# A change to a kernel

A Trainium2 kernel in raw Bass. Each change is traced through the code before it is run; then its result is given, and at the end why.

## The inputs

The reference program's inputs, by name, type and shape:

~~~text
L0_attn_x: float32 [8, 512, 128]
L0_attn_Wg: float32 [128, 128]
L0_attn_bg: float32 [128]
L0_attn_Wi: float32 [128, 128]
L0_attn_bi: float32 [128]
L0_attn_A: float32 [128]
L0_attn_Bp: float32 [128]
L0_attn_Cp: float32 [128]
L0_attn_Dp: float32 [128]
L0_attn_gamma: float32 [128]
L0_attn_beta: float32 [128]
L0_attn_Wfg: float32 [128, 128]
L0_attn_bfg: float32 [128]
L0_attn_Wfu: float32 [128, 128]
L0_attn_bfu: float32 [128]
L0_attn_Wfd: float32 [128, 128]
L0_attn_bfd: float32 [128]
L0_attn_Wo: float32 [128, 128]
L0_attn_bo: float32 [128]
L0_ffn_Wg: float32 [128, 12]
L0_ffn_Wup: float32 [12, 128, 512]
L0_ffn_bup: float32 [12, 512]
L0_ffn_Wdown: float32 [12, 512, 128]
L0_ffn_bdown: float32 [12, 128]
~~~

## The kernel

This version passes the check below. Parts that the changes do not touch are left out, as marked.

~~~python
from contextlib import ExitStack
import concourse.bass as bass
from concourse import mybir
F32 = mybir.dt.float32
BF16 = mybir.dt.bfloat16
F16 = mybir.dt.float16
U32 = mybir.dt.uint32
I32 = mybir.dt.int32
ALU = mybir.AluOpType
ACT = mybir.ActivationFunctionType
AX = mybir.AxisListType
P = 128
D = 128
HID = 512
C = HID // P
E = 12
EX = E + 1
K = 3
T = 4096
NH = 2
NT = T // P // NH
NQ = NT // 4
NTL = (K * NT * P + E * (P - 1)) // P
NG = (NTL + 3) // 4
GA = -((E * (P - 1) - K * NT * P * 3 // 4) // P) // 4
# ... lines 26 to 32 stand in the diff
NYS = 6
NROW = 7
RSQRT_SEED = float(0x5F3759DF)
R2, R1, R0 = 0.375145406, -3.335914569, 5.001549558
COUNTS = "worked out on the chip from counts of at most a half's tokens"
NPH = 4
TILES = [(n, n % 2, k) for n in range(NPH) for k in range(NTL)]
NI = len(TILES)
def size(g):
    return min(4, NTL - 4 * g)
# ... lines 43 to 74 left out
]
TABLES_A = [("V", "A0", 0), ("V", "A1", 1), ("V", "A2", 2)]
# ... lines 77 to 85 stand in the diff
        for x in engines:
            slots[x][i].append((kind, h, q, p))
    def tables(a, b, h, p):
        for engines, kind, at in TABLES_A:
            put(engines, a + at, kind, h, 0, p)
        for engines, kind, at in TABLES_B:
# ... lines 92 to 94 left out
    for engines, kind, q in FIRST:
        put(engines, -1, kind, 0, q, 0)
    for engines, kind, at in BIAS:
        put(engines, at, kind, 0, 0, 0)
    for q in range(NQ):
        for engines, kind, at in ROUTE:
            put(engines, ROUTE_AT[q] + at, kind, 1, q, 0)
    tables(*TABLES_AT[0], 1, 0)
    for n in (1, 2):
        h = n - 1
        for q in range(NQ):
            put("G", NTL * n + max(0, CHAIN[-1][2][NQ - 1] - NTL), "Y", h, q, 0)
        for q in range(NQ):
            for engines, kind, at in CHAIN:
                put(engines, NTL * n + at[q], kind, h, q, 1)
        tables(*(NTL * n + at for at in TABLES_AT[n]), h, 1)
# ... lines 111 to 116 stand in the diff
READ = {("A2", 1): 2, ("A3", 0): 3, ("A5", 1): 2}
def downs(i):
    return [i - 2, i - 1, i] if i == NI - 1 else [i - 2] if i >= 2 else []
def next_group(i):
    n, _, k = TILES[i]
    if k == (2 if n else 3):
# ... lines 123 to 128 stand in the diff
def firsts(i):
    n, _, k = TILES[i]
# ... lines 131 to 135 left out
def ring():
    used, last = {}, {}
    free, now, n = [0] * 4, -1, 0
    def take(step, count):
        nonlocal n
        for u in range(count):
            b = min(range(4), key=lambda x: (free[x], (x - n) % 4))
            used.setdefault(step, []).append((4 + b, last.get(b)))
            last[b] = (step, u)
            free[b] = now + READ.get((step[0], u), 1)
            n = b + 1
    take(("B", 0, 0, 0), 1)
    for i in range(-1, NI):
        now = i
        if i >= 0:
            for n0, j in firsts(i)[0] + firsts(i)[1]:
                take(("X", NG * n0, j, 0), 1)
# ... lines 153 to 159 stand in the diff
    def __init__(self, sem):
        self.sem, self.n = sem, 0
    def on(self, i):
        i.then_inc(self.sem, 1)
        self.n += 1
        return self.n
def macaron_kernel(nc, a, out):
    with ExitStack() as ctx:
        def sb(name, shape, dt=F32):
            return ctx.enter_context(nc.sbuf_tensor(name, shape, dt))
        def sem(name):
            return ctx.enter_context(nc.semaphore(name))
        psum = [ctx.enter_context(nc.psum_tensor(f"ps{i}", [P, 512], F32)) for i in range(8)]
# ... lines 173 to 176 left out
        yk = nc.dram_tensor("yk", [K * NT * P, D], F32, kind="Internal").ap()
        WU = [sb(f"WU{i}", [P, HID]) for i in range(NW)]
        WD = sb("WD", [P, E, HID])
        BU = sb("BU", [P, E * C])
        BD = sb("BD", [P, E * D])
        X = sb("X", [P, NH * NT, D])
        XN = [sb(f"XN{h}", [P, NT, DX[h]]) for h in range(NH)]
# ... lines 184 to 188 left out
        ident = sb("ident", [P, P])
        LT = sb("LT", [P, P], BF16)
        ones = sb("ones", [P, P], BF16)
        ioei, ioe = sb("ioei", [P, EX], I32), sb("ioe", [P, EX])
        capi, cap = sb("capi", [P, EX], I32), sb("cap", [P, EX])
# ... lines 194 to 199 stand in the diff
        st16, mv16 = sb("st16", [P, NT, 6]), sb("mv16", [P, NT, 2])
        v16, nr16, na16, nb16 = (sb(n, [P, NT]) for n in ("v16", "nr16", "na16", "nb16"))
# ... lines 202 to 205 left out
        PI, PM = sb("PI", [P, NT, K], I32), sb("PM", [P, NT, K], I32)
        PF, TF = sb("PF", [P, NT, K]), sb("TF", [P, NT, K])
        SG = sb("SG", [P, NTL], U32)
# ... lines 209 to 215 stand in the diff
        bor = [sb(f"bor{i}", [1, D]) for i in range(3)]
        bob = [sb(f"bob{i}", [1, D], BF16) for i in range(3)]
        BO3 = sb("BO3", [3, D], BF16)
        wfdT, wfo = sb("wfdT", [P, D]), sb("wfo", [P, D])
        sT, tg, ag = ([sb(f"{n}{c}", [P, 512]) for c in range(NQ)] for n in ("sT", "tg", "ag"))
# ... lines 221 to 232 left out
        V = [sb(f"V{h}", [P, NT, 8]) for h in range(NH)]
        dV, eV = sb("dV", [P, NT, K]), sb("eV", [P, NT, K])
        sV, rV = sb("sV", [P, NT]), sb("rV", [P, NT])
        WK = [sb(f"WK{h}", [P, NT, K]) for h in range(NH)]
        SX = [sb(f"SX{h}", [P, K, NT], U32) for h in range(NH)]
        RC = [sb(f"RC{h}", [P, 2, E]) for h in range(NH)]
        cnt, nte, end, base, dlt = (sb(n, [P, EX]) for n in ("cnt", "nte", "end", "base", "dlt"))
# ... lines 240 to 244 left out
        EF = [sb(f"EF{n}", [P, NTL]) for n in range(NPH)]
# ... lines 246 to 265 stand in the diff
        s_xn, s_tp, s_te, s_lg, s_m, s_ct, s_sx, s_taba, s_tab, s_dV, s_eV, s_sy, s_ep = (sem(n) for n in (
            "s_xn", "s_tp", "s_te", "s_lg", "s_m", "s_ct", "s_sx", "s_taba", "s_tab", "s_dV", "s_eV", "s_sy", "s_ep"))
        s_l0, s_xd, s_xn0, s_m0, s_ct0, s_sl0, s_end, s_tab0, s_tf, s_oh, s_ot, s_to, s_inv, s_sg = (sem(n) for n in (
            "s_l0", "s_xd", "s_xn0", "s_m0", "s_ct0", "s_sl0", "s_end", "s_tab0", "s_tf", "s_oh", "s_ot", "s_to", "s_inv",
            "s_sg"))
        s_x0, s_x1 = ([sem(f"{n}{j}") for j in range(4)] for n in ("s_x0", "s_x1"))
        s_xp0, s_xh0 = sem("s_xp0"), sem("s_xh0")
        s_xg = [sem(f"s_xg{i}") for i in range(NXL)]
        s_sc = [[sem(f"s_sc{h}{x}") for x in "ab"] for h in range(NH)]
        s_pad = [sem(f"s_pad{h}") for h in range(NH)]
        s_w = [sem(f"s_w{i}") for i in range(NW)]
        s_xl = [sem(f"s_xl{i}") for i in range(NXL)]
        s_xp, s_xh, s_row, s_up, s_h, s_dn, s_Y = (sem(n) for n in (
            "s_xp", "s_xh", "s_row", "s_up", "s_h", "s_dn", "s_Y"))
        s_ys, s_yk = ([sem(f"{n}{i}") for i in range(NYS)] for n in ("s_ys", "s_yk"))
        s_yg = [sem(f"s_yg{t}") for t in range(NT)]
        s_cb = [sem(f"s_cb{q}") for q in range(NQ)]
        s_l1, s_l2, s_n1, s_t1, s_e1, s_g2, s_i2, s_a2, s_c1, s_du, s_c2, s_t3, s_l3, s_n3 = (sem(n) for n in (
# ... lines 284 to 291 stand in the diff
        WDf = WD[:, :, :].rearrange("p e n -> p (e n)")
        def drained(use):
            (kind, h, q, p), u = use
            r, c = 4 * (2 * p + h) + q + 1, 4 * h + q + 1
            return {"T": (s_te, r), "L": (s_m, r), "K": (s_sx, r - NQ), "KB": (s_sl0, 1), "I": (s_sg, 1), "A1": (s_e1, c), "A2": ((s_a2, c), (s_c1, 2 * c - 1))[u % 2],
                    "A3": (s_n3, c), "A4": (s_e4, c), "A5": ((s_a5, s_u5)[u % 2], c), "A7": (s_X, c), "W0": (s_wt, 1), "W1": (s_wb, 2),
                    "X": (s_xh, h - h // NG) if h % NG else (s_xh0, 4 * (h // NG) + q + 1), "B": (s_bu, 1)}[kind]
# ... lines 299 to 306 left out
        def stored(m):
            if m < 3 * NG:
                return s_ys[m % NYS], 16 * (m // NYS + 1)
            return s_yk[m % NYS], 16 * sum(size(x % NG) for x in range(3 * NG, m + 1) if x % NYS == m % NYS)
# ... lines 311 to 316 left out
        def _(e):
            w_at, pad_at = {}, {}
            def load_x(q):
                e.dma_start(X[:, 4 * q:4 * q + 4, :], xv[:, 4 * q:4 * q + 4, :]).then_inc(s_x[q], 16)
            load_x(0)
            e.dma_start(wgate[:], a["ffn_Wg"]).then_inc(s_wg, 16)
# ... lines 323 to 329 stand in the diff
            e.dma_start(BD[:], a["ffn_bdown"].rearrange("(o e) d -> o (e d)", o=1).to_broadcast([P, E * D])
                        ).then_inc(s_bd, 16)
            e.wait_ge(s_cst, 1)
            e.dma_start(xn0[0:1, :], pad[0:1, 0:D]).then_inc(s_xn0, 16)
            for q in range(NQ):
                e.wait_ge(*((s_xd, q + 1) if q < NQ - 1 else (s_xn, 1)))
                e.dma_start(xn0[1:1 + NT * P, :].rearrange("(t p) d -> p t d", p=P)[:, 4 * q:4 * q + 4, :],
                            XN[0][:, 4 * q:4 * q + 4, 0:D]).then_inc(s_xn0, 16)
            for q in range(NQ, NH * NQ):
                load_x(q)
            for n in vec:
                e.dma_start(vec[n][:], a["attn_" + n].rearrange("(p o) -> p o", o=1)).then_inc(s_v, 16)
            for n in wat:
                e.dma_start(wat[n][:], a["attn_" + n]).then_inc(s_v, 16)
            e.wait_ge(s_cst, 1)
            for h in range(NH):
                e.dma_start(xs[h][E * CAP:ROWS, :], pad[:, 0:DX[h]]).then_inc(s_pad[h], 16)
# ... lines 347 to 359 left out
            def load_rows(m):
                n, g = m // NG, m % NG
                h = n % 2
                e.wait_ge(*tables_of(n, g))
                at = table(e, eR[n], g, ROWS - P)
                if g == 0:
                    e.wait_ge(*scattered(h, 0, n))
                if g == GA:
                    e.wait_ge(*scattered(h, NQ - 1, n))
                    e.wait_ge(s_pad[h], 16 * (1 + E * ((n + 1) // 2)))
                if m >= NXL:
                    e.wait_ge(s_xp, m - NXL + 1)
                if m >= 3 * NG + NXL:
                    e.wait_ge(s_row, g - NXL + 1)
                for j in range(size(g)):
                    e.dma_start(xl[m % NXL][:, j, 0:DX[h]], xs[h][bass.ds(at[j], P), :]
                                ).then_inc(s_xl[m % NXL] if g else s_x1[j], 16)
            def pads(h, x, p):
                n = 2 * p + h
                if x % 2 == 0:
                    e.wait_ge(s_ep, n)
                    _, at = nc.values_load_multi_w_load_instructions(
# ... lines 382 to 385 left out
                if p and h:
                    e.wait_ge(s_xp, NG * (h + 1))
                for j in (0, 1):
                    e.dma_start(xs[h][bass.ds(pad_at[2 * (x % 2) + j], P), :], pad[:, 0:DX[h]]).then_inc(s_pad[h], 16)
            def bias3():
# ... lines 391 to 396 stand in the diff
                    for t in range(NT):
                        e.wait_ge(s_yg[t], 16 * K)
                e.wait_ge(s_Y, NTL * n + 4 * g + size(g))
                e.dma_start(ys[n % 2].rearrange("(j p) d -> p j d", p=P)[:, 4 * g:4 * g + size(g), :],
                            Ys[m % NYS][:, 0:size(g), :]).then_inc(s_ys[m % NYS], 16)
            def store(g, a=0, b=4):
                e.dma_start(ov[:, 4 * g + a:4 * g + b, :], X[:, 4 * g + a:4 * g + b, :]).then_inc(s_out, 16)
            for i in range(4):
                load_w(i)
            for i, (n, h, k) in enumerate(TILES):
# ... lines 407 to 411 left out
                for q in range(2):
                    if n == 3 and k == FINAL_AT[4 * q + 3] + 4:
# ... lines 414 to 433 stand in the diff
            store(4)
            e.wait_ge(s_fin, 4)
            store(5)
            e.wait_ge(s_fe, 2)
            store(6)
            e.wait_ge(s_fin, 5)
            store(7)
            e.wait_ge(s_fin, 6)
            store(3, 0, 3)
            e.wait_ge(s_fin, 7)
            store(3, 3, 4)
            e.wait_ge(s_out, 16 * (NH * NQ + 1))
        @block.gpsimd
        def _(e):
# ... lines 448 to 450 left out
            e.affine_select(out=ident[:], in_=ident[:], compare_op=ALU.not_equal, fill=1.0, base=0, pattern=[[-1, P]],
                            channel_multiplier=1).then_inc(s_id, 1)
# ... lines 453 to 459 left out
            e.iota(toki[:], [[P, NT]], base=0, channel_multiplier=1).then_inc(s_iota, 1)
            po.on(e.memset(LT[:], 1.0))
            e.wait_ge(s_pool, po.n)
            po.on(e.affine_select(out=LT[:], in_=LT[:], compare_op=ALU.is_gt, fill=0.0, base=0, pattern=[[1, P]],
# ... lines 464 to 469 stand in the diff
                ge0[:], iotl[0:1, 0:4].rearrange("p (i o) -> p i o", o=1).to_broadcast([1, 4, E]),
                end[0:1, 0:E].rearrange("p (o e) -> p o e", o=1).to_broadcast([1, 4, E]), ALU.subtract))
# ... lines 472 to 538 left out
            for i in range(NTL, NI):
                for kind, h, q, p in SLOTS["G"][i]:
# ... lines 541 to 543 left out
                    elif kind == "Y":
                        for t in range(4 * q, 4 * q + 4):
# ... lines 546 to 552 stand in the diff
                scatter_y(3 * NTL + x)
            while got < K * NT:
# ... lines 555 to 557 left out
        def _(e):
            wd_at = {}
            def bank(step, u=0):
                b, before = USED[step][u]
                if before:
                    e.wait_ge(*drained(before))
                return psum[b]
            def turn4(ps, src):
                for j in range(4):
                    i = e.transpose(ps[:, j * P:(j + 1) * P], src[j], ident[:])
# ... lines 568 to 573 stand in the diff
                    e.wait_ge(*((s_xd, r) if r < NQ else (s_xn, r - 3)))
                    turn4(bank(step), xrq).then_inc(s_tp, 1)
                elif kind == "L":
                    e.wait_ge(s_te, r)
                    lg = bank(step)
# ... lines 579 to 581 left out
                elif kind == "KB":
# ... lines 583 to 588 left out
                    e.matmul(ct[:, NT * E:(NT + 1) * E], ones[:], MC16[:, :, NT - 1], start=True, stop=True,
                             skip_group_check=True).then_inc(s_ct0, 1)
# ... lines 591 to 599 left out
                elif kind == "K":
# ... lines 601 to 606 left out
                    e.matmul(ct[:, 4 * E:5 * E], ones[:], MC[q][:, :, 3], start=True, stop=True,
                             skip_group_check=True).then_inc(s_ct, 1)
# ... lines 609 to 621 left out
                elif kind == "A5":
                    e.wait_ge(s_e4, c)
                    e.matmul(bank(step)[:], wat["Wfg"][:], sT[q][:], start=True, stop=True).then_inc(s_g5, 1)
                    e.matmul(bank(step, 1)[:], wat["Wfu"][:], sT[q][:], start=True, stop=True).then_inc(s_i5, 1)
                elif kind == "W0":
                    e.transpose(bank(step)[:, 0:D], wat["Wfd"][:], ident[:]).then_inc(s_wp, 1)
                elif kind == "W1":
# ... lines 629 to 631 left out
                    e.matmul(wo[0:1, D:2 * D], vec["bfd"][:, 0:1], wat["Wo"][:], start=True, stop=True,
                             skip_group_check=True).then_inc(s_wo, 1)
                elif kind == "A7":
                    e.wait_ge(s_u5, c)
                    e.wait_ge(s_wb, 2)
                    e.wait_ge(s_b3, 48)
                    po = bank(step)
                    e.matmul(po[:, :].rearrange("p (t d) -> p t d", d=D), ones[0:3, :],
                             BO3[:, :].rearrange("p (o d) -> p o d", o=1).to_broadcast([3, 4, D]), start=True, stop=True)
                    for j in range(4):
# ... lines 642 to 647 stand in the diff
                e.wait_ge(*landed(m))
                for j in range(size(g)):
                    i = e.transpose(ps[:, j * P:(j + 1) * P], xl[m % NXL][:, j, 0:D], ident[:])
# ... lines 651 to 654 left out
            def turn_first(n, j):
# ... lines 656 to 658 left out
                e.transpose(ps[:, 0:P], xl[m % NXL][:, j, 0:D], ident[:]).then_inc(s_xp0 if j < 3 else s_xp, 1)
# ... lines 660 to 666 left out
            def up(i):
                n, h, k = TILES[i]
                m, j = NG * n + k // 4, k % 4
                e.wait_ge(s_w[i % NW], 16 * (i // NW + 1))
                e.wait_ge(*((s_xh, m - n) if k >= 4 else (s_xh0, 4 * n + j + 1)))
                if i >= 2:
# ... lines 673 to 679 stand in the diff
                r = wd_at.pop((NG * n + k // 4, k % 4))
                e.wait_ge(s_h, i + 1)
                if i >= 2:
                    e.wait_ge(s_Y, i - 1)
                for c in range(C):
                    x = e.matmul(YB[i % 2][:, 0:D], hT[i % 3][:, c * P:(c + 1) * P], WDf[:, bass.ds(r + c * P, P)],
# ... lines 686 to 692 stand in the diff
            warm(26)
            for step in SLOTS["P"][-1]:
# ... lines 695 to 698 left out
            e.wait_ge(s_wdn, 16 * E)
            e.wait_ge(s_v, 16 * (len(vec) + len(wat)))
            for i in range(NI):
# ... lines 702 to 708 left out
                if next_group(i) is not None and next_group(i) % NG:
                    turn_x(next_group(i))
                for step in SLOTS["P"][i]:
# ... lines 712 to 730 stand in the diff
                if kind == "T":
                    e.wait_ge(s_tp, r)
                    e.activation(sT[q][:], ps[0][:], ACT.Copy).then_inc(s_te, 1)
# ... lines 734 to 754 left out
                elif kind == "A1":
                    e.wait_ge(s_t1, c)
                    e.activation(sT[q][:], ps[0][:], ACT.Copy).then_inc(s_e1, 1)
                elif kind in ("A2", "A5"):
# ... lines 759 to 764 stand in the diff
                elif kind == "C2":
                    e.wait_ge(s_c1, 2 * c)
                    e.activation(ag[q][:], tg[q][:], ACT.Copy, scale=cD[:, 0:1]).then_inc(s_du, 1)
# ... lines 768 to 777 left out
                elif kind == "W0":
                    e.wait_ge(s_wp, 1)
                    e.activation(wfdT[:], ps[0][:, 0:D], ACT.Copy).then_inc(s_wt, 1)
                elif kind == "W1":
                    e.wait_ge(s_wo, 1)
                    e.wait_ge(s_wb, 1)
                    e.activation(wfo[:], ps[0][:, 0:D], ACT.Copy, scale=0.5).then_inc(s_wb, 1)
# ... lines 785 to 789 left out
                elif kind == "Z":
                    n = 2 * p + h
                    e.wait_ge(s_dV, n + 1)
                    e.activation(eV[:], dV[:], ACT.Exp).then_inc(s_eV, 1)
                    e.activation(gl[:], gl[:], ACT.Gelu)
            def turn_x(m):
                n, g = m // NG, m % NG
                w = size(g) * P
                e.wait_ge(*tables_of(n, g))
# ... lines 799 to 808 stand in the diff
                    e.wait_ge(*tables_of(n, 0))
# ... lines 810 to 819 stand in the diff
                b = b_at.pop((NG * n + k // 4, k % 4))
                e.wait_ge(s_up, i + 1)
                if i >= 3:
                    e.wait_ge(s_dn, i - 2)
# ... lines 824 to 828 left out
            e.activation(BU[:], psum[USED[("B", 0, 0, 0)][0][0]][:, 0:E * C], ACT.Copy).then_inc(s_bu, 1)
# ... lines 830 to 832 left out
            for i in range(NI):
# ... lines 834 to 841 left out
                if k == 2 and n:
                    m = NG * n - 1
                    e.wait_ge(s_Y, NTL * n)
                    e.dma_start(ys[(n - 1) % 2].rearrange("(j p) d -> p j d", p=P)[:, 4 * (NG - 1):NTL, :],
                                Ys[m % NYS][:, 0:size(NG - 1), :]).then_inc(s_ys[m % NYS], 16)
                if next_group(i) is not None and next_group(i) % NG:
                    turn_x(next_group(i))
# ... lines 849 to 864 stand in the diff
            dv = Tick(s_dv)
            bd_at = {}
            def stat(q, j, src):
                dv.on(e.bn_stats(st6[q][:, j, :], src))
# ... lines 869 to 904 left out
            def combine2(h, t):
# ... lines 906 to 919 left out
                stat(q, t % 4, X[:, NT * h + t, :])
                e.wait_ge(*((s_cb[q], h + 1) if t % 4 else (s_dv, dv.n - 1)))
# ... lines 922 to 927 stand in the diff
                ps = [psum[b] for b, _ in USED.get(step, [])]
                if kind == "N":
                    if p == 0:
                        e.wait_ge(s_x[g], 16)
# ... lines 932 to 937 left out
                elif kind == "L":
                    lg = ps[0]
# ... lines 940 to 960 left out
                    if h:
# ... lines 962 to 967 stand in the diff
                    e.wait_ge(s_ct, r - NQ)
# ... lines 969 to 997 left out
                    dv.on(e.tensor_tensor_scan(sT[q][:], vec["A"][:, 0:1].to_broadcast([P, 512]), tg[q][:], 0.0,
                                               ALU.mult, ALU.add))
                elif kind == "C3":
                    e.wait_ge(s_du, c)
                    e.wait_ge(s_dv, dv.n)
                    e.scalar_tensor_tensor(sT[q][:], sT[q][:], cB[:, 0:1], ag[q][:], ALU.mult, ALU.add).then_inc(s_c2, 1)
# ... lines 1004 to 1010 left out
                elif kind == "U5":
# ... lines 1012 to 1016 left out
                    e.scalar_tensor_tensor(tg[q][:], tg[q][:], 1.0, ag[q][:], ALU.add, ALU.mult).then_inc(s_u5, 1)
                elif kind == "A7":
                    e.wait_ge(s_p7, c)
# ... lines 1020 to 1026 stand in the diff
                    for n in range(3):
                        e.tensor_copy(bob[n][:], bor[n][:]).then_inc(s_bp, 1)
                        e.wait_ge(s_bp, 2 * n + 1)
                        if n < 2:
# ... lines 1031 to 1036 stand in the diff
                    e.tensor_scalar(cD[:], vec["Dp"][:], 0.5, None, ALU.mult)
                    dv.on(e.tensor_tensor(bc[:], vec["Bp"][:], vec["Cp"][:], ALU.mult))
                    e.wait_ge(s_dv, dv.n)
                    e.tensor_scalar(cB[:], bc[:], 0.5, None, ALU.mult).then_inc(s_ac, 1)
                elif kind in ("F0", "F1", "F2", "F3"):
                    combine(2, 4 * q + int(kind[1]))
                    if kind == "F3":
                        e.tensor_copy(gl[:], one[:, 0:1]).then_inc(s_fin, 1)
# ... lines 1045 to 1153 left out
            def first():
# ... lines 1155 to 1182 left out
                for q in range(NQ):
                    lg = psum[USED[("L", 0, q, 0)][0][0]]
# ... lines 1185 to 1252 left out
                e.tensor_copy(SG[:], psum[USED[("I", 0, 0, 0)][0][0]][:, 0:NTL]).then_inc(s_sg, 1)
# ... lines 1254 to 1274 left out
            def turn_x(m):
# ... lines 1276 to 1278 left out
                if n == 3:
                    if g:
                        e.wait_ge(*landed(m))
# ... lines 1282 to 1299 stand in the diff
                m = NG * n + k // 4
                if k % 4 == 0 and m >= NYS:
                    e.wait_ge(*stored(m - NYS))
                e.tensor_tensor(Ys[m % NYS][:, k % 4, :], YB[i % 2][:, 0:D], BD[:, bass.ds(bd_at.pop((m, k % 4)), D)],
                                ALU.add).then_inc(s_Y, 1)
# ... lines 1305 to 1315 left out
            e.memset(pad[:, DX[1] - 1:DX[1]], OUTSIDE).then_inc(s_cst, 1)
            e.wait_ge(s_iota, 1)
            e.tensor_copy(XN[1][:, :, DX[1] - 1], ytki[:])
            e.tensor_copy(ioe[:], ioei[:])
# ... lines 1320 to 1325 stand in the diff
            dv.on(e.tensor_copy(iotl[:], iotli[:]))
            first()
            e.wait_ge(s_bd, 16)
            turn_x(0)
            for i in range(NI):
# ... lines 1331 to 1334 left out
                for step in SLOTS["V"][i]:
# ... lines 1336 to 1352 stand in the diff
                    if t == 14:
                        e.wait_ge(s_dv, dv.n)
                    e.tensor_copy(gl[:], one[:, 0:1]).then_inc(s_fin, 1)
# ... lines 1356 to 1376 left out
~~~

## The check

Each version is built for the chip and then run in the instruction-level simulator with its race detector on. The run must end, and the outputs must be finite and agree with the reference within bounds. A version can fail by a data race, a semaphore race, a deadlock, NaN or inf, wrong values, a read of memory that it has not written, or a refusal by the build. The simulator fills memory that was never written with NaN and refuses most reads of bytes that still belong to an earlier tile.

## Change 1, to the kernel above

~~~diff
--- before.py
+++ after.py
@@ -26,7 +26,7 @@
 NA = 4 * GA
 CAP = NT * P + P
 ROWS = E * CAP + P
-DX = (D, D + 4)
+DX = (D, D + 7)
 OUTSIDE = 1.0e5
 NW = 6
 NXL = 3
@@ -77,9 +77,15 @@
 TABLES_B = [("V", "Z0", 0), ("A", "Z", 1), ("V", "Z1", 1), ("V", "Z2", 2), ("V", "Z3", 3), ("V", "Y0", 4), ("V", "Y1", 5),
             ("V", "Y2", 6), ("V", "Y3", 7)]
 TABLES_AT = ((34, 38), (48, 62), (50, 64))
-FETCHED = tuple(min(K * NT, 6 + (13 * k) // 25) for k in range(NTL))
-FINAL_AT = tuple(next((k + 8 for k in range(NTL - 8) if FETCHED[k] >= K * (t + 1)), NTL) for t in range(NT))
+GO = NG - 3
+NO = NTL - 4 * GO
+FETCHED = tuple(min(K * NT, 6 + (3 * k) // 5) for k in range(4 * GO))
+FINAL_AT = tuple(next((k + 12 + k // 15 for k in range(42) if FETCHED[k] >= K * (t + 1)), NTL) for t in range(NT))
 LATE = tuple(t for t in range(NT) if FINAL_AT[t] == NTL)
+HOTS = [("A", "OA", 45, 0), ("V", "OV", 46, 0), ("A", "OA", 49, 1), ("V", "OV", 50, 1), ("A", "OA", 51, 2),
+        ("V", "OV", 52, 2)]
+HOTS += [("V", "H", min(4 * GO + x + 2, NTL - 1), x) for x in range(NO)]
+HOTS += [("P", "H", min(4 * GO + x + 3, NTL - 1), x) for x in range(NO)]
 def schedule():
     slots = {x: {i: [] for i in range(-1, NI)} for x in "PAVGS"}
     def put(engines, i, kind, h, q, p):
@@ -111,6 +117,8 @@
     for t in range(NT):
         if t not in LATE:
             put("V", NTL * 3 + FINAL_AT[t], f"F{t % 4}", 0, t // 4, 1)
+    for engines, kind, at, x in HOTS:
+        put(engines, NTL * 3 + at, kind, 1, x, 2)
     return slots
 SLOTS = schedule()
 RING = {"T": 1, "L": 1, "K": 1, "KB": 1, "I": 1, "A1": 1, "A2": 2, "A3": 1, "A4": 1, "A5": 2, "A7": 1, "W0": 1, "W1": 1}
@@ -123,6 +131,8 @@
         return NG * n + 1
     if k == 1 and n:
         return NG * n
+    if n == 3 and k >= 4 * GO:
+        return {4 * GO: NG * n + NG - 2, 4 * GO + 2: NG * n + NG - 1}.get(k)
     if k and k % 4 == 0 and k // 4 + 1 < NG:
         return NG * n + k // 4 + 1
     return None
@@ -153,7 +163,8 @@
             if next_group(i) is not None and next_group(i) % NG:
                 take(("X", next_group(i), 0, 0), 1)
         for step in SLOTS["P"][i]:
-            take(step, RING[step[0]])
+            if step[0] != "H":
+                take(step, RING[step[0]])
     return used, last
 USED, LAST = ring()
 class Tick:
@@ -194,6 +205,9 @@
         ioci, ioc = sb("ioci", [P, NT], I32), sb("ioc", [P, NT])
         iotli, iotl = sb("iotli", [P, NTL], I32), sb("iotl", [P, NTL])
         toki, ytki = sb("toki", [P, NT], I32), sb("ytki", [P, NT], I32)
+        io5, qoff, tb = sb("io5", [P, 512]), sb("qoff", [P, NQ]), sb("tb", [P, NO, NQ])
+        dl, em, eqo = sb("dl", [P, NO, K]), sb("em", [P, NO, 2]), sb("eqo", [P, NO, 2])
+        wr, sl, rl = (sb(n, [P, NO]) for n in ("wr", "sl", "rl"))
         iopi, iop = sb("iopi", [P, P], I32), sb("iop", [P, P], F16)
         iotpi, iotp = sb("iotpi", [P, NTL], I32), sb("iotp", [P, NTL], F16)
         tok = sb("tok", [P, NT])
@@ -209,7 +223,7 @@
         ge0, EFf, ei0 = sb("ge0", [1, 4, E]), sb("EFf", [1, 4]), sb("ei0", [1, 4])
         eF = sb("eF", [1, 4], U32)
         EFp, eip = sb("EFp", [1, NTL]), sb("eip", [1, NTL])
-        gl = sb("gl", [P, 1])
+        gl, go = sb("gl", [P, 1]), sb("go", [P, 3])
         one = sb("one", [P, EX])
         pad = sb("pad", [P, DX[1]])
         bur = sb("bur", [E * C, P])
@@ -246,20 +260,23 @@
         eB, eD, eW, eR = ([sb(f"{x}{n}", [1, NTL], U32) for n in range(NPH)] for x in ("eB", "eD", "eW", "eR"))
         eP = [sb(f"eP{n}", [1, E], U32) for n in range(NPH)]
         xl = [sb(f"xl{i}", [P, 4, DX[1]]) for i in range(NXL)]
-        xT = [sb(f"xT{i}", [P, 512]) for i in range(2)]
+        xT = [sb(f"xT{i}", [P, 512]) for i in range(3)]
         hT = [sb(f"hT{i}", [P, HID]) for i in range(3)]
         Ys = [sb(f"Ys{i}", [P, 4, D]) for i in range(NYS)]
         eq, dk = sb("eq", [P, 4, 2]), sb("dk", [P, 4])
         row = [sb(f"row{i}", [P, 4], U32) for i in range(NROW)]
         YG = sb("YG", [P, NT, K, D])
-        YL = WD[:, :, :].rearrange("p e n -> p (e n)").rearrange("p (t k d) -> p t k d", k=K, d=D)
+        YLW = WD[:, :, :].rearrange("p e n -> p (e n)").rearrange("p (t k d) -> p t k d", k=K, d=D)
+        YL = [XN[h][:, :, :].rearrange("p t d -> p (t d)")[:, 0:4 * K * D].rearrange("p (t k d) -> p t k d", k=K, d=D)
+              for h in range(NH)] + [YLW[:, 0:4], YLW[:, 4:8]]
+        HOT = [sT, tg, ag]
         hot = YG[:, :, :, :].rearrange("p t k d -> p (t k d)").bitcast(F16)
         PO = hot[:, 0:NT * K * P].rearrange("p (t k r) -> p t k r", k=K, r=P)
         TO = hot[:, NT * K * P:NT * K * (P + NTL)].rearrange("p (t k i) -> p t k i", k=K, i=NTL)
         TE = hot[:, NT * K * (P + NTL):NT * K * (P + 2 * NTL)].rearrange("p (t k i) -> p t k i", k=K, i=NTL)
         s_x = [sem(f"s_x{i}") for i in range(NH * NQ)]
-        s_wg, s_v, s_bur, s_bor, s_b3, s_wdn, s_bd = (sem(n) for n in (
-            "s_wg", "s_v", "s_bur", "s_bor", "s_b3", "s_wdn", "s_bd"))
+        s_wg, s_v, s_bur, s_b3, s_wdn, s_bd = (sem(n) for n in (
+            "s_wg", "s_v", "s_bur", "s_b3", "s_wdn", "s_bd"))
         s_dv, s_pool = sem("s_dv"), sem("s_pool")
         s_iota, s_id, s_lt, s_cst, s_bp, s_ac, s_but, s_bu = (sem(n) for n in (
             "s_iota", "s_id", "s_lt", "s_cst", "s_bp", "s_ac", "s_but", "s_bu"))
@@ -284,8 +301,8 @@
             "s_l1", "s_l2", "s_n1", "s_t1", "s_e1", "s_g2", "s_i2", "s_a2", "s_c1", "s_du", "s_c2", "s_t3", "s_l3", "s_n3"))
         s_t4, s_e4, s_g5, s_i5, s_a5, s_u5, s_wp, s_wt, s_wo, s_wb, s_p7, s_X = (sem(n) for n in (
             "s_t4", "s_e4", "s_g5", "s_i5", "s_a5", "s_u5", "s_wp", "s_wt", "s_wo", "s_wb", "s_p7", "s_X"))
-        s_fin, s_out, s_fs, s_fp, s_fe = (sem(n) for n in ("s_fin", "s_out", "s_fs", "s_fp", "s_fe"))
-        s_fy = [sem(f"s_fy{q}") for q in range(NQ)]
+        s_fin, s_out, s_fs, s_fp, s_fe, s_zk, s_ol, s_oe, s_ho, s_hd = (sem(n) for n in (
+            "s_fin", "s_out", "s_fs", "s_fp", "s_fe", "s_zk", "s_ol", "s_oe", "s_ho", "s_hd"))
         xv = a["x"].rearrange("b s d -> (b s) d").rearrange("(t p) d -> p t d", p=P)
         ov = out.rearrange("b s d -> (b s) d").rearrange("(t p) d -> p t d", p=P)
         wup = a["ffn_Wup"].rearrange("e p n -> (e p) n")
@@ -323,7 +340,7 @@
             for q in range(1, NQ):
                 load_x(q)
             e.dma_start(bur[:], a["ffn_bup"].rearrange("e (c d) -> (e c) d", d=P)).then_inc(s_bur, 16)
-            e.dma_start(bor[0][:], a["attn_bo"].rearrange("(o d) -> o d", o=1)).then_inc(s_bor, 16)
+            e.dma_start(bor[0][:], a["attn_bo"].rearrange("(o d) -> o d", o=1)).then_inc(s_bur, 16)
             for x in range(E):
                 e.dma_start(WD[:, x, :].rearrange("p (c d) -> p c d", d=D),
                             a["ffn_Wdown"][x].rearrange("(c p) d -> p c d", p=P)).then_inc(s_wdn, 16)
@@ -391,6 +408,11 @@
                 for n in range(3):
                     e.wait_ge(s_bp, 2 * n + 1)
                     e.dma_start(BO3[n:n + 1, :], bob[n][:]).then_inc(s_b3, 16)
+            def zero_yk(x):
+                if x == 0:
+                    e.wait_ge(s_iota, 2)
+                e.dma_start(yk.rearrange("(p t k) d -> p t k d", t=NT, k=K)[:, 4 * (x // K):4 * (x // K) + 4, x % K, :],
+                            ag[NQ - 1][:].rearrange("p (t d) -> p t d", d=D)).then_inc(s_zk, 16)
             def store_y(m):
                 n, g = m // NG, m % NG
                 if n == 2 and g == 0:
@@ -414,20 +436,25 @@
                         e.wait_ge(s_fin, q + 1)
                         store(q)
                 m = NG * n + k // 4
-                if n and k % 4 == 0 and k // 4 + 2 < NG:
+                if n == 0 and k % 2 == 0 and 12 <= k < 12 + 2 * NQ * K:
+                    zero_yk((k - 12) // 2)
+                if n and k % 4 == 0 and k // 4 + 2 < NG - (n == 3):
                     load_rows(m + 2)
+                if n == 3 and k == 4 * (GO - 1) + 1:
+                    load_rows(NG * 4 - 1)
                 if i + 4 < NI:
                     load_w(i + 4)
                 if n < 3 and k % 4 == 2 and k >= 4:
                     store_y(m - 1)
                 if n + 1 < NPH and k in (NTL - 3, NTL - 2):
                     load_rows(NG * (n + 1) + k - (NTL - 3))
-            e.wait_ge(s_dn, NI)
-            for m in range(4 * NG - NYS, 4 * NG):
+            for m in range(3 * NG + GO - NYS, 3 * NG + GO):
                 e.wait_ge(*stored(m))
             for q in range(NQ):
+                if q == 2:
+                    e.wait_ge(s_dn, NI)
                 src = yk.rearrange("(p t k) d -> p t k d", t=NT, k=K)
-                e.dma_start(YL[:, 4 * q:4 * q + 4, :, :], src[:, 4 * q:4 * q + 4, :, :]).then_inc(s_fy[q], 16)
+                e.dma_start(YL[q], src[:, 4 * q:4 * q + 4, :, :]).then_inc(s_x[q], 16)
             e.wait_ge(s_fin, 3)
             store(2)
             e.wait_ge(s_fe, 1)
@@ -464,6 +491,9 @@
                                   channel_multiplier=-1))
             e.wait_ge(s_pool, po.n)
             e.memset(ones[:], 1.0).then_inc(s_lt, 1)
+            e.iota(ag[2][:].bitcast(I32).rearrange("p (j r) -> p j r", r=P), [[K, 4], [K * NT, P]], base=0,
+                   channel_multiplier=0)
+            e.memset(ag[NQ - 1][:], 0.0).then_inc(s_iota, 1)
             e.wait_ge(s_iota, 1)
             e.wait_ge(s_end, 1)
             po.on(e.tensor_tensor(
@@ -546,7 +576,8 @@
                             for k in range(K):
                                 gather_y(h, t, k)
             got = 0
-            for x in range(NTL):
+            e.wait_ge(s_zk, 16 * NQ * K)
+            for x in range(4 * GO):
                 while got < FETCHED[x]:
                     gather_y(2, got // K, got % K)
                     got += 1
@@ -568,6 +599,9 @@
                 return i
             def side(step):
                 kind, h, q, p = step
+                if kind == "H":
+                    spread(q)
+                    return
                 r, c = 4 * (2 * p + h) + q + 1, 4 * h + q + 1
                 xrq = [XN[h][:, 4 * q + j, 0:D] for j in range(4)]
                 if kind == "T":
@@ -642,6 +676,19 @@
                         i = e.matmul(po[:, j * P:(j + 1) * P], tg[q][:, j * P:(j + 1) * P], wfo[:],
                                      start=False, stop=True, skip_group_check=True)
                     i.then_inc(s_p7, 1)
+            def spread(x):
+                i = NI - NO + x
+                m, j = 3 * NG + TILES[i][2] // 4, TILES[i][2] % 4
+                if x == 0:
+                    for b in range(NQ):
+                        e.wait_ge(*drained(LAST[b]))
+                e.wait_ge(s_ho, x + 1)
+                e.wait_ge(s_Y, i + 1)
+                for q in range(NQ):
+                    for t in range(4):
+                        z = e.matmul(psum[4 + q][:, t * P:(t + 1) * P], HOT[x % 3][q][:, t * P:(t + 1) * P],
+                                     Ys[m % NYS][:, j, :], start=(x == 0), stop=True, skip_group_check=True)
+                z.then_inc(s_hd, 1)
             def turn_x(m):
                 n, g = m // NG, m % NG
                 ps = bank(("X", m, 0, 0))
@@ -673,7 +720,7 @@
                     e.wait_ge(s_h, i - 1)
                 for c in range(C):
                     x = e.matmul(HB[i % 2][:, c * P:(c + 1) * P], WU[i % NW][:, c * P:(c + 1) * P],
-                                 xT[m % 2][:, j * P:(j + 1) * P], start=True, stop=True)
+                                 xT[m % 3][:, j * P:(j + 1) * P], start=True, stop=True)
                 x.then_inc(s_up, 1)
             def down(i):
                 n, h, k = TILES[i]
@@ -686,7 +733,7 @@
                                  start=(c == 0), stop=(c == C - 1))
                 x.then_inc(s_dn, 1)
             e.wait_ge(s_id, 1)
-            e.wait_ge(s_bur, 16)
+            e.wait_ge(s_bur, 32)
             e.transpose(bank(("B", 0, 0, 0))[:, 0:E * C], bur[:], ident[0:E * C, 0:E * C]).then_inc(s_but, 1)
             e.wait_ge(s_lt, 1)
             e.wait_ge(s_wg, 16)
@@ -712,19 +759,24 @@
                     side(step)
             for x, q in enumerate((0, 2)):
                 g = NQ + q
-                e.wait_ge(*drained(LAST[x]))
-                e.matmul(psum[4 + x][:], ident[:], X[:, 4 * g:4 * g + 4, :].rearrange("p t d -> p (t d)"),
-                         start=True, stop=False)
+                e.matmul(psum[4 + q][:], ident[:], X[:, 4 * g:4 * g + 4, :].rearrange("p t d -> p (t d)"),
+                         start=False, stop=True, skip_group_check=True)
                 for k in range(K):
                     e.wait_ge(s_fs, K * x + k + 1)
-                    i = e.matmul(psum[4 + x][:].rearrange("p (t d) -> p t d", d=D), ident[:], YL[:, 4 * q:4 * q + 4, k, :],
-                                 start=False, stop=(k == K - 1))
+                    i = e.matmul(psum[4 + q][:].rearrange("p (t d) -> p t d", d=D), ident[:], YL[q][:, :, k, :],
+                                 start=False, stop=True, skip_group_check=True)
                 i.then_inc(s_fp, 1)
         @block.scalar
         def _(e):
             b_at = {}
             def side(step):
                 kind, h, q, p = step
+                if kind == "OA":
+                    w = size(GO + q)
+                    e.wait_ge(s_ol, q + 1)
+                    e.activation(dl[:, 4 * q:4 * q + w, :], dl[:, 4 * q:4 * q + w, :], ACT.Exp).then_inc(s_oe, 1)
+                    e.activation(go[:, q:q + 1], one[:, 0:1], ACT.Gelu)
+                    return
                 r, c = 4 * (2 * p + h) + q + 1, 4 * h + q + 1
                 xrq = [XN[h][:, 4 * q + j, 0:D] for j in range(4)]
                 ps = [psum[b] for b, _ in USED.get(step, [])]
@@ -759,6 +811,8 @@
                     e.wait_ge(*((s_g2, c) if kind == "A2" else (s_g5, c)))
                     half, whole = (bgh, vec["bg"]) if kind == "A2" else (bfgh, vec["bfg"])
                     e.wait_ge(s_ac, 1)
+                    if kind == "A2" and h == 0 and q == NQ - 1:
+                        e.wait_ge(s_zk, 16 * NQ * K)
                     e.activation(tg[q][:], ps[0][:], ACT.Tanh, bias=half[:, 0:1], scale=0.5)
                     e.activation(ag[q][:], ps[0][:], ACT.Identity, bias=whole[:, 0:1]).then_inc(
                         s_a2 if kind == "A2" else s_a5, 1)
@@ -799,10 +853,10 @@
                 for j, v in enumerate(table(e, eB[n], g, C * (E - 1))):
                     b_at[(m, j)] = v
                 e.wait_ge(s_xp, m + 1)
-                if m >= 2:
-                    n2, g2 = (m - 2) // NG, (m - 2) % NG
+                if m >= 3:
+                    n2, g2 = (m - 3) // NG, (m - 3) % NG
                     e.wait_ge(s_up, NTL * n2 + 4 * g2 + size(g2))
-                e.activation(xT[m % 2][:, 0:w], psum[USED[("X", m, 0, 0)][0][0]][:, 0:w], ACT.Copy).then_inc(s_xh, 1)
+                e.activation(xT[m % 3][:, 0:w], psum[USED[("X", m, 0, 0)][0][0]][:, 0:w], ACT.Copy).then_inc(s_xh, 1)
             def turn_first(n, j):
                 m = NG * n
                 if j == 0:
@@ -810,10 +864,10 @@
                     for x, v in enumerate(table(e, eB[n], 0, C * (E - 1))):
                         b_at[(m, x)] = v
                     if n:
-                        n2, g2 = (m - 2) // NG, (m - 2) % NG
+                        n2, g2 = (m - 3) // NG, (m - 3) % NG
                         e.wait_ge(s_up, NTL * n2 + 4 * g2 + size(g2))
                 e.wait_ge(*((s_xp0, 3 * n + j + 1) if j < 3 else (s_xp, m + 1)))
-                e.activation(xT[m % 2][:, j * P:(j + 1) * P], psum[USED[("X", m, j, 0)][0][0]][:, 0:P], ACT.Copy
+                e.activation(xT[m % 3][:, j * P:(j + 1) * P], psum[USED[("X", m, j, 0)][0][0]][:, 0:P], ACT.Copy
                              ).then_inc(s_xh0, 1)
             def gelu(i):
                 n, h, k = TILES[i]
@@ -849,16 +903,16 @@
                 for step in SLOTS["A"][i]:
                     side(step)
             for x, q in enumerate((0, 2)):
-                e.wait_ge(s_fy[q], 16)
+                e.wait_ge(s_x[q], 32)
                 for k in range(K):
                     for j in range(4):
-                        y = YL[:, 4 * q + j, k, :]
+                        y = YL[q][:, j, k, :]
                         i = e.activation(y, y, ACT.Copy, scale=WK[1][:, 4 * q + j, k:k + 1])
                     i.then_inc(s_fs, 1)
             for x, q in enumerate((0, 2)):
                 g = NQ + q
                 e.wait_ge(s_fp, x + 1)
-                e.activation(X[:, 4 * g:4 * g + 4, :].rearrange("p t d -> p (t d)"), psum[4 + x][:], ACT.Copy
+                e.activation(X[:, 4 * g:4 * g + 4, :].rearrange("p t d -> p (t d)"), psum[4 + q][:], ACT.Copy
                              ).then_inc(s_fe, 1)
         @block.vector
         def _(e):
@@ -922,6 +976,9 @@
                 stat(q, t % 4 + 1, X[:, NT * h + t + 1, :])
             def side(step):
                 kind, h, q, p = step
+                if kind in ("OV", "H"):
+                    weigh(q) if kind == "OV" else hots(q)
+                    return
                 r, c = 4 * (2 * p + h) + q + 1, 4 * h + q + 1
                 g = 4 * h + q
                 xq = [X[:, 4 * g + j, :] for j in range(4)]
@@ -962,6 +1019,7 @@
                         if p:
                             e.wait_ge(*scattered(h, q, 1))
                         e.tensor_copy(XN[1][:, 4 * q:4 * q + 4, D:D + K], IX[q][:, :, 0:K])
+                        e.tensor_copy(XN[1][:, 4 * q:4 * q + 4, D + K:D + 2 * K], v[:, :, 0:K])
                 elif kind == "K":
                     ct = ps[0]
                     before = cap[:, 0:E] if q == 0 else RC[h][:, (q - 1) % 2, :]
@@ -1020,7 +1078,7 @@
                     x4 = X[:, 4 * g:4 * g + 4, :]
                     e.tensor_tensor(x4, x4, ps[0][:, :].rearrange("p (t d) -> p t d", d=D), ALU.add).then_inc(s_X, 1)
                 elif kind == "W1":
-                    e.wait_ge(s_bor, 16)
+                    e.wait_ge(s_bur, 32)
                     e.wait_ge(s_wo, 1)
                     e.tensor_tensor(bor[0][:], bor[0][:], ps[0][0:1, D:2 * D], ALU.add).then_inc(s_wb, 1)
                     e.wait_ge(s_wb, 1)
@@ -1031,6 +1089,8 @@
                             e.tensor_tensor(bor[n + 1][:], bor[n][:], bob[n][:], ALU.subtract).then_inc(s_bp, 1)
                             e.wait_ge(s_bp, 2 * n + 2)
                 elif kind == "B3":
+                    e.wait_ge(s_iota, 2)
+                    e.tensor_copy(io5[:], ag[2][:].bitcast(I32))
                     e.wait_ge(s_v, 16 * (len(vec) + len(wat)))
                     e.tensor_scalar(bgh[:], vec["bg"][:], 0.5, None, ALU.mult)
                     e.tensor_scalar(bfgh[:], vec["bfg"][:], 0.5, None, ALU.mult)
@@ -1282,18 +1342,48 @@
                     else:
                         for j in range(4):
                             e.wait_ge(s_x1[j], 16 * n)
+                    hit = eq[:, 0:k, :] if g < GO else eqo[:, 4 * (g - GO):4 * (g - GO) + k, :]
                     dv.on(e.tensor_tensor(
-                        eq[:, 0:k, :], xl[m % NXL][:, 0:k, D + 1:D + K],
+                        hit, xl[m % NXL][:, 0:k, D + 1:D + K],
                         EF[n][:, 4 * g:4 * g + k].rearrange("p (j o) -> p j o", o=1).to_broadcast([P, k, 2]), ALU.is_equal))
                     e.wait_ge(s_dv, dv.n)
-                    dv.on(e.scalar_tensor_tensor(dk[:, 0:k], eq[:, 0:k, 1], 2.0, eq[:, 0:k, 0], ALU.mult, ALU.add))
-                    e.wait_ge(s_dv, dv.n)
-                    if g >= NROW:
-                        e.wait_ge(*stored(m - NROW))
-                    e.tensor_tensor(row[g % NROW][:, 0:k], dk[:, 0:k], xl[m % NXL][:, 0:k, DX[1] - 1], ALU.add
-                                    ).then_inc(s_row, 1)
+                    if g < GO:
+                        dv.on(e.scalar_tensor_tensor(dk[:, 0:k], eq[:, 0:k, 1], 2.0, eq[:, 0:k, 0], ALU.mult, ALU.add))
+                        e.wait_ge(s_dv, dv.n)
+                        if g >= NROW:
+                            e.wait_ge(*stored(m - NROW))
+                        e.tensor_tensor(row[g % NROW][:, 0:k], dk[:, 0:k], xl[m % NXL][:, 0:k, DX[1] - 1], ALU.add
+                                        ).then_inc(s_row, 1)
+                    else:
+                        at = 4 * (g - GO)
+                        lg = xl[m % NXL][:, 0:k, D + K:D + 2 * K]
+                        dv.on(e.tensor_tensor(
+                            tb[:, at:at + k, :], xl[m % NXL][:, 0:k, DX[1] - 1:DX[1]].to_broadcast([P, k, NQ]),
+                            qoff[:, :].rearrange("p (o q) -> p o q", o=1).to_broadcast([P, k, NQ]), ALU.subtract))
+                        e.tensor_tensor(dl[:, at:at + k, :], lg, lg[:, :, 0:1].to_broadcast([P, k, K]), ALU.subtract
+                                        ).then_inc(s_ol, 1)
                 for j, v in enumerate(table(e, eD[n], g, D * (E - 1))):
                     bd_at[(m, j)] = v
+            def weigh(x):
+                a, b = 4 * x, 4 * x + size(GO + x)
+                e.wait_ge(s_oe, x + 1)
+                dv.on(e.tensor_scalar(em[:, a:b, :], dl[:, a:b, 1:K], 1.0, None, ALU.subtract))
+                dv.on(e.tensor_reduce(sl[:, a:b], dl[:, a:b, :], AX.X, ALU.add))
+                e.wait_ge(s_dv, dv.n - 1)
+                dv.on(e.tensor_tensor(em[:, a:b, :], em[:, a:b, :], eqo[:, a:b, :], ALU.mult))
+                e.wait_ge(s_dv, dv.n - 1)
+                dv.on(e.reciprocal(rl[:, a:b], sl[:, a:b]))
+                e.wait_ge(s_dv, dv.n - 1)
+                dv.on(e.scalar_tensor_tensor(wr[:, a:b], em[:, a:b, 0], 1.0, em[:, a:b, 1], ALU.add, ALU.add))
+                e.wait_ge(s_dv, dv.n)
+                dv.on(e.scalar_tensor_tensor(wr[:, a:b], wr[:, a:b], 0.5, rl[:, a:b], ALU.mult, ALU.mult))
+            def hots(x):
+                if x >= 3:
+                    e.wait_ge(s_hd, x - 2)
+                e.wait_ge(s_dv, dv.n)
+                for q in range(NQ):
+                    i = e.tensor_scalar(HOT[x % 3][q][:], io5[:], tb[:, x, q:q + 1], wr[:, x:x + 1], ALU.is_equal, ALU.mult)
+                i.then_inc(s_ho, 1)
             def bias_down(i):
                 n, h, k = TILES[i]
                 e.wait_ge(s_dn, i + 1)
@@ -1320,6 +1410,7 @@
             e.tensor_copy(cap[:], capi[:])
             e.tensor_scalar(capt[:], capi[:, 0:E], 1.0 / P, None, ALU.mult)
             e.tensor_copy(ioc[:], ioci[:])
+            e.tensor_scalar(qoff[:], ioci[:, 0:NQ], 4.0 * K / P, None, ALU.mult)
             e.tensor_copy(iop[:], iopi[:])
             e.tensor_copy(iotp[:], iotpi[:])
             e.tensor_scalar(tok[:], toki[:], 1.0, None, ALU.add)
@@ -1336,17 +1427,17 @@
                     side(step)
             def last(q):
                 g = NQ + q
-                e.wait_ge(s_fy[q], 16)
+                e.wait_ge(s_x[q], 32)
                 for k in range(K):
                     for j in range(4):
                         if k:
                             e.wait_ge(s_dv, dv.n - 3)
-                        i = e.scalar_tensor_tensor(X[:, 4 * g + j, :], YL[:, 4 * q + j, k, :],
-                                                   WK[1][:, 4 * q + j, k:k + 1], X[:, 4 * g + j, :], ALU.mult, ALU.add)
-                        if k == K - 1 and j == 3:
-                            i.then_inc(s_fin, 1)
-                        else:
-                            dv.on(i)
+                        dv.on(e.scalar_tensor_tensor(X[:, 4 * g + j, :], YL[q][:, j, k, :], WK[1][:, 4 * q + j, k:k + 1],
+                                                     X[:, 4 * g + j, :], ALU.mult, ALU.add))
+                e.wait_ge(s_hd, NO)
+                e.wait_ge(s_dv, dv.n)
+                x4 = X[:, 4 * g:4 * g + 4, :].rearrange("p t d -> p (t d)")
+                e.tensor_tensor(x4, x4, psum[4 + q][:], ALU.add).then_inc(s_fin, 1)
             for t in LATE:
                 combine(2, t)
                 if t in (11, 14, 15):
~~~

### Trace

1. Hunks in order.
- `DX` D+4 to D+7: XN[1], xs[1], xl and pad rows widen.
- Constants: GO, NO, FETCHED, FINAL_AT, HOTS.
- schedule/next_group/ring: kinds OA, OV and H; groups 13 and 14 of phase 3 turn at k=48 and k=50; H takes no ring bank.
- SBUF: io5, qoff, tb, dl, em, eqo, wr, sl, rl, go, a third xT; YL becomes four views; HOT aliases sT/tg/ag.
- Semaphores: s_bor merges into s_bur, s_fy into s_x; new s_zk, s_ol, s_oe, s_ho, s_hd.
- Sync: zero_yk, load_rows timing, the tail. Gpsimd: iota into ag[2], memset of ag[3], a wait before scatters.
- Tensor: `spread` into psum[4..7], new tail. Scalar: OA, s_zk wait, xT ring. Vector: weigh, hots, turn_x, last.

2. Constants. NT=16, NQ=4, NTL=7668//128=59, NG=15, NI=236, GO=12, NO=11. The groups are of 4, 4 and 3 tiles, so sizes sum to 11. FETCHED[41]=30, so t=0..9 get a slot (t=9 at 40+12+2=54), and LATE is 10..15. The scatter loop covers tiles 0..47 of phase 3; tiles 48..58 go through `spread`.

3. Row columns. Index columns are D..D+2, logits D+3..D+5, the token row D+6 = DX[1]-1. `lg` reads D+K:D+2K, which matches the new `XN[1][..., D + K:D + 2 * K]` copy. The pad memset below the last column is in left-out lines; nothing is concluded from it.

4. Is the one-hot index right? io5 holds 3j+48r. The token row is taken as 48p+3t, consistent with yk's "(p t k)" layout. tb subtracts 12q if ioci steps by 128 (its iota is left out). Equality then needs t-4q = j+16(r-p); t-4q lies in -12..15, so only r=p and j=t-4q match. OUTSIDE=1e5 exceeds 48·127+9 and matches nothing. The weight is 1+em0+em1 = the chosen exponential, times 0.5/sum. These agree.

5. ag[2] and ag[3] before the attention. The iota has no increment, but the following memset raises s_iota to 2. B3 waits for 2 and copies io5 before its `s_ac` increment, and A2 waits `s_ac`. Zero DMAs run at k=12,14..34 of phase 0, twelve of them; `e.wait_ge(s_zk, 16 * NQ * K)` holds A2 with q=3 and the phase-3 scatters until all twelve have landed. The hazard on ag[3] is closed by that wait.

6. s_bur and s_x. Both s_bur readers wait for 32, the total of the two DMAs, so no partial count passes. s_x[q] reaches 16 from load_x, and 32 only from the tail load, far after the early waits at 16.

7. xl and xT slots. load_rows(58) runs at k=44, load_rows(59) at k=45. The latter waits s_xp for m=56 and s_row ≥ 14-3+1=12; s_row counts g=0..11, exactly 12, so it is reachable. xT reuse waits for ups of m-3, matching `m % 3`. No overwrite here.

8. Could the slots deadlock? turn_x(57) on Vector is at k=44, OA 0 at 45, OV 0 at 46; group 13: 48, 49, 50; group 14: 50, 51, 52. hots(x) runs at min(50+x,58), spread(x) at min(51+x,58). hots(3) at 53 needs s_hd 1, from spread(0) at Tensor trip 51, which needs s_Y of tile 48 (Vector trip 50 by the two-tile lag) and s_ho 1. At trip 58, hots(8), hots(9) and hots(10) need s_hd 6, 7 and 8; spread(7) itself needs only s_ho 8, given at trip 57. No cycle appears, assuming Y work precedes side slots in the partly printed loops.

9. Banks 4..7. Before x=0, spread waits `drained(LAST[b])` for all four banks. The last ring use is the turn of m=59 at k=50; spread begins at 51. So no reader of an earlier tenant remains.

10. YL. Views 0 and 1 take 1536 columns of XN[0] and XN[1] (at least 2048 wide); views 2 and 3 lie in WD, whose last matmul readers are covered by `if q == 2: e.wait_ge(s_dn, NI)`. stored(51..56) covers all four-tile scatters into yk. The older XN readers include the scatter DMAs, which are waited for before row loads.

11. Now the accumulation in `spread`. For each q, four matmuls write columns t·128..t·128+127 of psum[4+q], one 2 KiB bank, with
`start=(x == 0), stop=True, skip_group_check=True`.
At x=0 all four, t=0,1,2,3, carry start. Does a later start leave the earlier columns' state intact? The Trainium skill's PSUM page says a first_mm matmul clears the written bits, not the data, of the whole bank over the quadrants it writes. M is 128, so all four quadrants are involved.

12. By hand for bank 4, x=0 (tile 48):
- t=0: clear all, write cols 0..127, bits set there.
- t=1: clear all, including 0..127; set 128..255.
- t=2: clear all; set 256..383.
- t=3: clear all; set 384..511.
Data of all four blocks is present, but bits are set only on 384..511.

13. x=1 (tile 49), start=False. t=0: bits clear on 0..127, so the product overwrites tile 48's data; likewise t=1 and t=2. t=3 adds. All bits are set from then on, so x=2..10 accumulate properly. The same happens in banks 5, 6 and 7. A matmul without start adds only where the bit is set.

14. Does anything restore the lost part? zero_yk cleared yk and scatter_y covers only x < 48, so tile 48's rows are zero there. The tail matmuls `start=False` add X and YL to the bank, and `last` adds psum to X; neither recomputes tile 48. So three of every four token columns (t mod 4 in 0..2) lose tile 48's contribution.

15. Is tile 48 real work? 6144 assignments need at least 48 tiles; twelve experts with counts not all multiples of 128 need more, so index 48 normally holds real tokens. About three quarters of its tokens lose one expert's weighted output. The values stay finite, since old bank data is overwritten by a real product. `skip_group_check=True` keeps the group check out, and no error accompanies this on the chip.

16. Remaining operands: hots uses two fp32 [P,1] scalars; Vector's last add has one PSUM input; Tensor's tail writes banks 4 and 6 while Vector reads 5 and 7 after s_hd 11. All legal. SBUF grows by roughly 5 KiB per partition; the total cannot be formed from the printed lines.

17. Weighing. Ordering, slots and banks hold on the printed lines. The start flag on all four column blocks loses tile 48 on every schedule, deterministically and without an error. The forecast is finite but wrong outputs in the second half's tokens.

Verdict before the run: it gives wrong values (chance of passing: 6 in 100).

### Result

The version passed the check.

## Why change 1 passed

A near version failed with a data race:

~~~text
RaceCondition: Single-core race (core 0)
WRITE(gl) without proper synchronization with prior op WRITE(gl) which is Activation instruction #1182, but this WRITE is only synchronized with Activation instructions through #1167.
Prior Instruction I-22875 : ACT Activation out=[dt.float32@gl_set:[[1, 128], [1, 1]]] in=[dt.float32@gl_set:[[1, 128], [1, 1]], 0, 1, 0] func=ActivationFunctionType.Gelu 
Current Instruction I-27446 : DVE TensorCopy wait:S[s_cb1]>=3 out=[dt.float32@gl_set:[[1, 128], [1, 1]]] in=[dt.float32@one_set:[[13, 128], [1, 1]]]  update:S[s_fin]++1
~~~

From that version to this one:

~~~diff
--- before.py
+++ after.py
@@ -224,5 +224,5 @@
         eF = sb("eF", [1, 4], U32)
         EFp, eip = sb("EFp", [1, NTL]), sb("eip", [1, NTL])
-        gl = sb("gl", [P, 1])
+        gl, go = sb("gl", [P, 1]), sb("go", [P, 3])
         one = sb("one", [P, EX])
         pad = sb("pad", [P, DX[1]])
@@ -775,6 +775,6 @@
                     w = size(GO + q)
                     e.wait_ge(s_ol, q + 1)
-                    e.activation(dl[:, 0:w, :], dl[:, 0:w, :], ACT.Exp).then_inc(s_oe, 1)
-                    e.activation(gl[:], gl[:], ACT.Gelu)
+                    e.activation(dl[:, 4 * q:4 * q + w, :], dl[:, 4 * q:4 * q + w, :], ACT.Exp).then_inc(s_oe, 1)
+                    e.activation(go[:, q:q + 1], one[:, 0:1], ACT.Gelu)
                     return
                 r, c = 4 * (2 * p + h) + q + 1, 4 * h + q + 1
~~~

The place most easily broken is the new table warm-up on the scalar queue. The passing version writes `go[:, q:q + 1]` from `one`, and each `q` owns its column.

The near version wrote `gl` there. Its message names an ACT Gelu on `gl` and a DVE copy of `one` to `gl` with `s_fin` and `s_cb1`>=3. That fits `F3` for t=7, at k=44 (likely). `turn_x` on vector raises `s_ol`, freeing `OA`. Vector first waits on `s_oe` in `OV` at k=46, after that copy, and the `s_oe` increment sits before the Gelu in any case, so nothing tells vector at the copy that the Gelu ended. In the old kernel, `Z`'s Gelu on `gl` ran long before the `F` copies, and later scalar increments that vector had waited for covered it (likely). The `4 * q` offset in `dl` also keeps each group's exponentials on its own rows.

The start flags of `spread` remain an open matter. The Trainium skill says a starting matmul clears the written-bits of its whole bank, which would lose tile 48 for three of four columns. The passing run disagrees with the forecast drawn from it. Likely the loss stays within bounds; this was not run. Nothing about the chip is settled.

The trace in hindsight. Steps 11 to 15 carried the wrong forecast. The reading of `start=(x == 0)` follows the skill page's rule, but step 17 assumed without checking that the checker's bounds would catch the loss. The printed code does not decide that, so certainty of wrong outputs was too much. The passing version still has those lines, and on a chip the page's rule would stand against them (not run).

The place no step visited is `e.activation(go[:, q:q + 1], one[:, 0:1], ACT.Gelu)`. Step 1 lists `go` only. Asking why a new scratch was made beside `gl`, and which increment follows the Gelu, would have shown the `F3` copy `e.tensor_copy(gl[:], one[:, 0:1])` as the neighbour to fear.

Step 8's slot numbers, step 7's waits and step 2's constants recount correctly. Step 8 is wrong that `spread(7)` needs only `s_ho` 8: `e.wait_ge(s_Y, i + 1)` also holds it for tile 55, which by the same two-tile lag comes at trip 57, so its finding of no cycle stands.

To carry over. When a change adds an instruction after an engine's last increment, check who else writes its output, since that increment does not cover it. A PSUM loss drawn from the bank-wide clear should be kept separate from the forecast of wrong values, since the check compares the outputs within bounds.
